# Final routed-expert combine split into an early lower-slot gather and a late upper-slot gather

A Trainium2 kernel in raw Bass, reviewed for correctness before it was run.

## The reference

~~~python
import numpy as np
import jax
import jax.numpy as jnp
def _softmax(x, axis=-1):
    return jax.nn.softmax(x, axis=axis)
def _gelu(x):
    return jax.nn.gelu(x, approximate=True)
def _silu(x):
    return jax.nn.silu(x)
def _sigmoid(x):
    return jax.nn.sigmoid(x)
def _layernorm(x, axis=-1, eps=1e-05):
    m = jnp.mean(x, axis=axis, keepdims=True)
    v = jnp.var(x, axis=axis, keepdims=True)
    return (x - m) / jnp.sqrt(v + eps)
def _scatter_add(tgt, idx, src, axis=0):
    return tgt.at[idx].add(src)
def _segment_sum(src, seg, n):
    return jax.ops.segment_sum(src, seg, n)
kernel_name = 'mk_flamingo_gated_d2_seqx_r4_5ebe53'
def setup_inputs(seed: int=0):
    np.random.seed(seed)
    _w = jnp.asarray
    def _rec_inputs():
        import jax
        import jax.numpy as jnp
        _rk = jax.random.key(seed)
        x = -0.000125 + 0.9999 * jax.random.normal(jax.random.fold_in(_rk, 1), (4, 512, 512), jnp.float32)
        _lenS = 512 - jax.random.randint(jax.random.fold_in(_rk, 7), (4,), 0, max(1, 512 // 4) + 1, jnp.int32)
        _lenS2 = 512 - jax.random.randint(jax.random.fold_in(_rk, 8), (4,), 0, max(1, 512 // 4) + 1, jnp.int32)
        itok_BxS_13_99985 = jax.random.randint(jax.random.fold_in(_rk, 11), (4, 512), 13, 99986, jnp.int32)
        _ctx_2048P = jax.random.normal(jax.random.fold_in(_rk, 12), (4, 16, 512), jnp.float32)
        _ctx_2048c = jax.random.dirichlet(jax.random.fold_in(_rk, 512), 0.3 * jnp.ones((16,), jnp.float32), (4, 512))
        _ctx_2048t = jnp.einsum('bsk,bkd->bsd', _ctx_2048c, _ctx_2048P)
        _ctx_2048t = _ctx_2048t * jax.lax.rsqrt(jnp.mean(jnp.square(_ctx_2048t)) + 1e-12) * 0.953939
        ctx_2048 = 6.82029e-06 + 0.0200006 * (_ctx_2048t + 0.3 * jax.random.normal(jax.random.fold_in(_rk, 612), (4, 512, 512), jnp.float32))
        _g = jax.random.normal(jax.random.fold_in(_rk, 9001), (2, 2), jnp.float32)
        _g = jnp.sign(_g) * jnp.maximum(jnp.abs(_g), 1.0) + (_g == 0) * 1.0
        g_xattn = _g[0]
        g_ffn = _g[1]
        return (x, itok_BxS_13_99985, ctx_2048, g_xattn, g_ffn)
    x, itok_BxS_13_99985, ctx_2048, g_xattn, g_ffn = _rec_inputs()
    def _L0_xattn_setup():
        import jax, jax.numpy as jnp
        import numpy as np
        B, S, D = (4, 1024, 512)
        E = 4
        F = 2048 // E
        VOCAB = 25000
        key = jax.random.key(seed)
        k1, k2, k3, k4, k5 = jax.random.split(key, 5)
        hidden_states = jax.random.normal(k1, (B, S, D), dtype=jnp.float32)
        token_ids = jax.random.randint(k2, (B, S), 0, VOCAB, dtype=jnp.int64)
        Wg = jax.random.normal(k3, (E, F, D), dtype=jnp.float32) * 0.02
        Wu = jax.random.normal(k4, (E, F, D), dtype=jnp.float32) * 0.02
        Wd = jax.random.normal(k5, (E, D, F), dtype=jnp.float32) * 0.02
        return {'hidden_states': hidden_states, 'token_ids': token_ids, 'Wg': Wg, 'Wu': Wu, 'Wd': Wd}
    _L0_xattn_all = _L0_xattn_setup()
    _L0_xattn_in = {k: v for k, v in _L0_xattn_all.items() if k in ()}
    del _L0_xattn_all
    def _L0_ffn_setup():
        import jax, jax.numpy as jnp
        import numpy as np
        HIDDEN = 512
        INTER = 2048
        SCALE = 64.0
        def fwht(x):
            orig_shape = x.shape
            n = orig_shape[-1]
            x = x.reshape(-1, n)
            h = 1
            while h < n:
                x = x.reshape(-1, n // (2 * h), 2, h)
                a, b = (x[:, :, 0, :], x[:, :, 1, :])
                x = jnp.stack([a + b, a - b], axis=2).reshape(-1, n)
                h *= 2
            return (x / jnp.sqrt(jnp.asarray(n, x.dtype))).reshape(orig_shape)
        key = jax.random.key(seed)
        ks = jax.random.split(key, 8)
        inp = jax.random.normal(ks[0], (4, 512, HIDDEN), dtype=jnp.float32)
        SU_ug = jnp.where(jax.random.bernoulli(ks[1], 0.5, (HIDDEN,)), 1.0, -1.0).astype(jnp.float32)
        SU_dp = jnp.where(jax.random.bernoulli(ks[2], 0.5, (INTER,)), 1.0, -1.0).astype(jnp.float32)
        Wscale_ug = jax.random.uniform(ks[3], (2 * INTER,), jnp.float32, 0.5, 1.5)
        Wscale_dp = jax.random.uniform(ks[4], (HIDDEN,), jnp.float32, 0.5, 1.5)
        W_up = jax.random.normal(ks[5], (INTER, HIDDEN), dtype=jnp.float32) * 0.02
        W_gate = jax.random.normal(ks[6], (INTER, HIDDEN), dtype=jnp.float32) * 0.02
        W_down = jax.random.normal(ks[7], (HIDDEN, INTER), dtype=jnp.float32) * 0.02
        return {'input': inp, 'SU_ug': SU_ug, 'SU_dp': SU_dp, 'Wscale_ug': Wscale_ug, 'Wscale_dp': Wscale_dp, 'W_up': W_up, 'W_gate': W_gate, 'W_down': W_down}
    _L0_ffn_all = _L0_ffn_setup()
    _L0_ffn_in = {k: v for k, v in _L0_ffn_all.items() if k in ('SU_ug', 'SU_dp', 'Wscale_ug', 'Wscale_dp', 'W_up', 'W_gate', 'W_down')}
    del _L0_ffn_all
    def _L1_xattn_setup():
        import jax, jax.numpy as jnp
        import numpy as np
        B_DIM, T_DIM, C_DIM = (16, 256, 512)
        def _wkv(w, u, k, v):
            Bn, Tn, Cn = k.shape
            NEG_INF = jnp.float32(-1e+38)
            def step(carry, kv_t):
                p, q, o = carry
                kt, vt = kv_t
                no = jnp.maximum(o, u + kt)
                A = jnp.exp(o - no)
                E = jnp.exp(u + kt - no)
                y = (A * p + E * vt) / (A * q + E)
                no2 = jnp.maximum(w + o, kt)
                A2 = jnp.exp(w + o - no2)
                E2 = jnp.exp(kt - no2)
                return ((A2 * p + E2 * vt, A2 * q + E2, no2), y)
            init = (jnp.zeros((Bn, Cn), k.dtype), jnp.zeros((Bn, Cn), k.dtype), jnp.full((Bn, Cn), NEG_INF, k.dtype))
            kT = jnp.moveaxis(k, 1, 0)
            vT = jnp.moveaxis(v, 1, 0)
            _, yT = jax.lax.scan(step, init, (kT, vT))
            return jnp.moveaxis(yT, 0, 1)
        key = jax.random.key(seed)
        k1, k2, k3, k4 = jax.random.split(key, 4)
        w = -jnp.exp(jax.random.normal(k1, (C_DIM,), jnp.float32))
        u = jax.random.normal(k2, (C_DIM,), jnp.float32)
        k = jax.random.normal(k3, (B_DIM, T_DIM, C_DIM), jnp.float32)
        v = jax.random.normal(k4, (B_DIM, T_DIM, C_DIM), jnp.float32)
        return {'B': B_DIM, 'T': T_DIM, 'C': C_DIM, 'w': w, 'u': u, 'k': k, 'v': v}
    _L1_xattn_all = _L1_xattn_setup()
    _L1_xattn_in = {k: v for k, v in _L1_xattn_all.items() if k in ('w', 'u')}
    del _L1_xattn_all
    def _L1_ffn_setup():
        import jax, jax.numpy as jnp
        import numpy as np
        BS, SLEN, DIM, HID, E, TOPK = (4, 512, 512, 448, 8, 2)
        key = jax.random.key(seed)
        ks = jax.random.split(key, 9)
        s = 0.02
        return {'x': jax.random.normal(ks[0], (BS, SLEN, DIM), jnp.float32), 'gate_w': jax.random.normal(ks[1], (DIM, E), jnp.float32) * s, 'w1': jax.random.normal(ks[2], (E, DIM, HID), jnp.float32) * s, 'w2': jax.random.normal(ks[3], (E, HID, DIM), jnp.float32) * s, 'w3': jax.random.normal(ks[4], (E, DIM, HID), jnp.float32) * s, 'sw1': jax.random.normal(ks[5], (DIM, HID), jnp.float32) * s, 'sw2': jax.random.normal(ks[6], (HID, DIM), jnp.float32) * s, 'sw3': jax.random.normal(ks[7], (DIM, HID), jnp.float32) * s, 'expert_bias': jnp.zeros((E,), jnp.float32)}
    _L1_ffn_all = _L1_ffn_setup()
    _L1_ffn_in = {k: v for k, v in _L1_ffn_all.items() if k in ('gate_w', 'w1', 'w2', 'w3', 'sw1', 'sw2', 'sw3', 'expert_bias')}
    del _L1_ffn_all
    return {'x': x, 'itok_BxS_13_99985': itok_BxS_13_99985, 'ctx_2048': ctx_2048, 'g_xattn': g_xattn, 'g_ffn': g_ffn, 'L0_ffn_SU_ug': _L0_ffn_in['SU_ug'], 'L0_ffn_SU_dp': _L0_ffn_in['SU_dp'], 'L0_ffn_Wscale_ug': _L0_ffn_in['Wscale_ug'], 'L0_ffn_Wscale_dp': _L0_ffn_in['Wscale_dp'], 'L0_ffn_W_up': _L0_ffn_in['W_up'], 'L0_ffn_W_gate': _L0_ffn_in['W_gate'], 'L0_ffn_W_down': _L0_ffn_in['W_down'], 'L1_xattn_w': _L1_xattn_in['w'], 'L1_xattn_u': _L1_xattn_in['u'], 'L1_ffn_gate_w': _L1_ffn_in['gate_w'], 'L1_ffn_w1': _L1_ffn_in['w1'], 'L1_ffn_w2': _L1_ffn_in['w2'], 'L1_ffn_w3': _L1_ffn_in['w3'], 'L1_ffn_sw1': _L1_ffn_in['sw1'], 'L1_ffn_sw2': _L1_ffn_in['sw2'], 'L1_ffn_sw3': _L1_ffn_in['sw3'], 'L1_ffn_expert_bias': _L1_ffn_in['expert_bias']}
def reference(x, itok_BxS_13_99985, ctx_2048, g_xattn, g_ffn, L0_ffn_SU_ug, L0_ffn_SU_dp, L0_ffn_Wscale_ug, L0_ffn_Wscale_dp, L0_ffn_W_up, L0_ffn_W_gate, L0_ffn_W_down, L1_xattn_w, L1_xattn_u, L1_ffn_gate_w, L1_ffn_w1, L1_ffn_w2, L1_ffn_w3, L1_ffn_sw1, L1_ffn_sw2, L1_ffn_sw3, L1_ffn_expert_bias):
    import jax
    import jax.numpy as jnp
    def _L0_xattn_ref(hidden_states, token_ids, Wg, Wu, Wd):
        import jax, jax.numpy as jnp
        import numpy as np
        B, S, D = (4, 1024, 512)
        E = 4
        F = 2048 // E
        VOCAB = 25000
        tokens_per_expert = VOCAB // E
        tid = jnp.clip(token_ids, 0, VOCAB - 1)
        expert_ids = jnp.minimum(tid // tokens_per_expert, E - 1)
        out = jnp.zeros_like(hidden_states)
        for e in range(E):
            g = jax.nn.silu(jnp.einsum('bsd,fd->bsf', hidden_states, Wg[e]))
            u = jnp.einsum('bsd,fd->bsf', hidden_states, Wu[e])
            y = jnp.einsum('bsf,df->bsd', g * u, Wd[e])
            out = jnp.where((expert_ids == e)[..., None], y, out)
        return out
    def _L0_ffn_ref(input, SU_ug, SU_dp, Wscale_ug, Wscale_dp, W_up, W_gate, W_down):
        import jax, jax.numpy as jnp
        import numpy as np
        HIDDEN = 512
        INTER = 2048
        SCALE = 64.0
        def fwht(x):
            orig_shape = x.shape
            n = orig_shape[-1]
            x = x.reshape(-1, n)
            h = 1
            while h < n:
                x = x.reshape(-1, n // (2 * h), 2, h)
                a, b = (x[:, :, 0, :], x[:, :, 1, :])
                x = jnp.stack([a + b, a - b], axis=2).reshape(-1, n)
                h *= 2
            return (x / jnp.sqrt(jnp.asarray(n, x.dtype))).reshape(orig_shape)
        n = SU_ug.shape[0]
        x = input.reshape(-1, n)
        x = fwht(x * SU_ug) / SCALE
        x_up = x @ W_up.T * (Wscale_ug[:INTER] * SCALE)
        x_gate = x @ W_gate.T * (Wscale_ug[INTER:] * SCALE)
        x = jax.nn.silu(x_gate) * x_up
        x = fwht(x * SU_dp) / SCALE
        x = x @ W_down.T * (Wscale_dp * SCALE)
        return x.reshape(input.shape)
    def _L1_xattn_ref(B, T, C, w, u, k, v):
        import jax, jax.numpy as jnp
        import numpy as np
        B_DIM, T_DIM, C_DIM = (16, 256, 512)
        def _wkv(w, u, k, v):
            Bn, Tn, Cn = k.shape
            NEG_INF = jnp.float32(-1e+38)
            def step(carry, kv_t):
                p, q, o = carry
                kt, vt = kv_t
                no = jnp.maximum(o, u + kt)
                A = jnp.exp(o - no)
                E = jnp.exp(u + kt - no)
                y = (A * p + E * vt) / (A * q + E)
                no2 = jnp.maximum(w + o, kt)
                A2 = jnp.exp(w + o - no2)
                E2 = jnp.exp(kt - no2)
                return ((A2 * p + E2 * vt, A2 * q + E2, no2), y)
            init = (jnp.zeros((Bn, Cn), k.dtype), jnp.zeros((Bn, Cn), k.dtype), jnp.full((Bn, Cn), NEG_INF, k.dtype))
            kT = jnp.moveaxis(k, 1, 0)
            vT = jnp.moveaxis(v, 1, 0)
            _, yT = jax.lax.scan(step, init, (kT, vT))
            return jnp.moveaxis(yT, 0, 1)
        return _wkv(w, u, k, v)
    def _L1_ffn_ref(x, gate_w, w1, w2, w3, sw1, sw2, sw3, expert_bias):
        import jax, jax.numpy as jnp
        import numpy as np
        BS, SLEN, DIM, HID, E, TOPK = (4, 512, 512, 448, 8, 2)
        bs, slen, dim = x.shape
        T = bs * slen
        xf = x.reshape(T, dim)
        scores = jax.nn.softmax((xf @ gate_w).astype(jnp.float32), axis=-1)
        _, sel = jax.lax.top_k(scores + expert_bias[None, :], TOPK)
        top_scores = jnp.take_along_axis(scores, sel, axis=1)
        flat_sel = sel.reshape(-1)
        counts = jnp.bincount(flat_sel, length=E).astype(jnp.int32)
        order = jnp.argsort(flat_sel, stable=True)
        top_scores_sorted = top_scores.reshape(-1)[order]
        token_idx = order // TOPK
        routed_in = xf[token_idx] * top_scores_sorted[:, None]
        h = jax.nn.silu(jax.lax.ragged_dot(routed_in, w1, counts)) * jax.lax.ragged_dot(routed_in, w3, counts)
        routed_out = jax.lax.ragged_dot(h, w2, counts)
        out = jax.nn.silu(xf @ sw1) * (xf @ sw3) @ sw2
        out = out.at[token_idx].add(routed_out)
        return out.reshape(bs, slen, dim)
    x = x + jnp.tanh(g_xattn[0]) * _L0_xattn_ref(_layernorm(x, axis=-1), itok_BxS_13_99985, ctx_2048, ctx_2048, ctx_2048)
    x = x + jnp.tanh(g_ffn[0]) * _L0_ffn_ref(_layernorm(x, axis=-1), L0_ffn_SU_ug, L0_ffn_SU_dp, L0_ffn_Wscale_ug, L0_ffn_Wscale_dp, L0_ffn_W_up, L0_ffn_W_gate, L0_ffn_W_down)
    x = x + jnp.tanh(g_xattn[1]) * _L1_xattn_ref(4, 512, 512, L1_xattn_w, L1_xattn_u, _layernorm(x, axis=-1), ctx_2048)
    x = x + jnp.tanh(g_ffn[1]) * _L1_ffn_ref(_layernorm(x, axis=-1), L1_ffn_gate_w, L1_ffn_w1, L1_ffn_w2, L1_ffn_w3, L1_ffn_sw1, L1_ffn_sw2, L1_ffn_sw3, L1_ffn_expert_bias)
    return x
_drawn_inputs = setup_inputs
def setup_inputs(seed=0):
    import zlib
    import numpy as np
    out = dict(_drawn_inputs(seed))
    spreads = {'g_ffn': (-1.0, 0.6), 'L1_ffn_expert_bias': (0.0, 0.8)}
    factors = {'L1_xattn_w': 8.0,
     'L1_xattn_u': 8.0,
     'L1_ffn_gate_w': 8.0,
     'L1_ffn_w1': 8.0,
     'L1_ffn_w2': 8.0,
     'L1_ffn_w3': 8.0,
     'L1_ffn_sw1': 8.0,
     'L1_ffn_sw2': 8.0,
     'L1_ffn_sw3': 8.0}
    for name, (base, spread) in spreads.items():
        noise = np.random.default_rng([zlib.crc32(name.encode()), seed]).standard_normal(out[name].shape)
        drawn = base * np.exp(spread * noise) if base else spread * noise
        out[name] = jnp.asarray(drawn.astype(out[name].dtype))
    for name, factor in factors.items():
        out[name] = (out[name] * factor).astype(out[name].dtype)
    return out
~~~

## The kernel before

This version passed the check below.

Parts that the change does not touch are left out, as marked.

~~~python
import concourse.bass as bass
from concourse import mybir
from contextlib import ExitStack
ALU = mybir.AluOpType
ACT = mybir.ActivationFunctionType
AX = mybir.AxisListType
F32 = mybir.dt.float32
F32R = mybir.dt.float32r
I32 = mybir.dt.int32
P = 128
D = 512
DC = D // P
TOK = 2048
TT = TOK // P
EPS = 1e-5
E0 = 4
VOCAB = 25000
NT0 = TT + E0 - 1
F0 = 2048
FC = F0 // P
FB = 256
NJ = F0 // FB
NB = 4
NK = F0 // P
NG = NB * NK
T_SUG, T_SDP, T_WUP, T_WGT, T_DEC, T_BON, T_ROWS = 0, 4, 20, 36, 52, 56, 60
NU = NB * DC
BIG = 34.0
LOWEST = -1.0e38
KEY_T, VALUE_T, BACK_T = (0, 2, 3, 5), (1, 3, 4, 6), (2, 4, 5, 7)
E1 = 8
HID = 448
HC = 4
HP = HID // HC
HELD = 8
NT1 = 2 * TT + E1 - 1
G_W = HID + E1
W_1, W_3, W_2, W_W = 0, HC * G_W, HC * (G_W + HID), HC * (G_W + HID + D)
TURNS = [("up", t) for t in range(5)] + [
    ("up", 5), ("router", 8), ("up", 6), ("router", 9), ("up", 7), ("router", 10), ("up", 8), ("router", 11),
    ("up", 9), ("router", 12), ("router", 13), ("router", 14), ("router", 15)] + [("up", t) for t in range(10, TT)]
NTURN = len(TURNS)
MORE = NTURN - TT
C_ID, C_TRI, C_ONES, C_H, C_H4, C_H16, C_THR, C_IOTA = 0, 128, 256, 384, 512, 640, 768, 784
C_HALF = C_IOTA + 48
C_W = C_HALF + 4
def program(nc, x, tok, ctx, g_xattn, g_ffn, su_ug, su_dp, wscale_ug, wscale_dp, w_up, w_gate, w_down,
            wkv_w, wkv_u, gate_w, w1, w2, w3, sw1, sw2, sw3, expert_bias, consts, out):
    es = ExitStack()
    with es:
        def sem(name):
            return es.enter_context(nc.semaphore(name))
        bank = [es.enter_context(nc.psum_tensor(f"bank{i}", [P, 512], F32)) for i in range(8)]
        xs_dram = nc.dram_tensor("xs_sorted", ((NT0 + E0) * P, D), F32).ap()
        xs1_dram = nc.dram_tensor("xs1_sorted", (NT1 * P, D), F32).ap()
        y1_dram = nc.dram_tensor("y1_all", ((TT + NT1) * P, D), F32).ap()
        y_dram = nc.dram_tensor("y_sorted", (NT0 * P, D), F32).ap()
        gu_dram = nc.dram_tensor("gate_up_split", (NJ * 2 * P, 2048), F32).ap()
        dn_dram = nc.dram_tensor("down_split", (NJ * P, 2048), F32).ap()
# ... lines 60 to 67 left out
        cst = keep("cst", [P, C_W])
        gates = keep("gates", [P, 4])
        zero = keep("zero", [P, P])
        slot = keep("slot", [P, TT], I32)
# ... lines 72 to 78 left out
        rstd = keep("rstd", [P, TT])
        xres = keep("xres", [P, TT, D])
        Hr = keep("Hr", [P, P], F32R)
        lg = keep("lg", [P, TT, E1])
# ... lines 83 to 86 left out
        ground = top[0]
        def place(name, shape, at, dt=F32):
            return nc.alloc_sbuf_tensor_at(name, shape, dt, offset=ground + at)
        def run(at, *parts):
            made = []
            for part in parts:
                made.append(place(part[0], part[1], at, part[2] if len(part) > 2 else F32))
                size = 4
                for n in part[1][1:]:
# ... lines 96 to 98 left out
        KB = 1024
        RING, DOWN, WD16, WN, X_A, X_B, HIDDEN, XNB, WKV = (
            0, 32 * KB, 48 * KB, 80 * KB, 94464, 94464 + 16 * KB, 94464 + 32 * KB, 94464 + 44 * KB, 94464 + 46 * KB)
        W_AT = 3840
        xs0, xs1, xh0, xh1, xl0, xl1, sg0, sg1, mid0, mid1, hh0, hh1, hl0, hl1, ysb0, ysb1 = run(
            RING, ("xs0", [P, D]), ("xs1", [P, D]), ("xh0", [P, DC, P], F32R), ("xh1", [P, DC, P], F32R),
            ("xl0", [P, DC, P], F32R), ("xl1", [P, DC, P], F32R), ("sg0", [P, D]), ("sg1", [P, D]),
# ... lines 106 to 108 left out
        hh, hl, ysb = (hh0, hh1), (hl0, hl1), (ysb0, ysb1)
        xn = place("xn", [P, 4, D], RING + 20 * KB)
        nat = place("nat", [P, 2, DC, D], DOWN)
        wh = place("wh", [P, E0 * DC, D], X_A, F32R)
        wl = place("wl", [P, E0 * DC, D], X_A + 32 * KB, F32R)
        wdn, tok_sb, ge, mask, base, cmp, ntile, tend, tstart, tlast, tspare, tlast_i, tcmp, tex, tex_i, slot_f = run(
            X_A + 64 * KB, ("wdn", [P, 2, 8, P]), ("tok_sb", [P, TT], I32), ("ge", [P, TT + 1, E0 + 1]),
            ("mask", [P, TT + 1, E0]), ("base", [P, TT + 1, E0]), ("cmp", [P, E0, TT]), ("ntile", [P, E0]),
            ("tend", [P, E0]), ("tstart", [P, E0]), ("tlast", [P, E0]), ("tspare", [P, E0]), ("tlast_i", [P, E0], I32),
            ("tcmp", [P, 48, E0 - 1]), ("tex", [P, 48]), ("tex_i", [P, 48], I32), ("slot_f", [P, TT]))
        G = place("G", [P, 2, 2, 2, 2, DC, P], RING, F32R)
        DN = place("DN", [P, 2, 2, 2, D], DOWN, F32R)
        wd16 = place("wd16", [P, FC, D], WD16)
        wn0, wn1, wdt = run(WN, ("wn0", [P, 8, P]), ("wn1", [P, 8, P]), ("wdt", [P, 2, D]))
        wn = (wn0, wn1)
        xTh = [place(f"xTh{i}", [P, DC, 512], (X_A, X_B)[i], F32R) for i in range(2)]
        xTl = [place(f"xTl{i}", [P, DC, 512], (X_A, X_B)[i] + 8 * KB, F32R) for i in range(2)]
        bs0, bs1, bhh0, bhh1, bhl0, bhl1 = run(
            HIDDEN, ("bs0", [P, 512]), ("bs1", [P, 512]), ("bhh0", [P, 512], F32R), ("bhh1", [P, 512], F32R),
            ("bhl0", [P, 512], F32R), ("bhl1", [P, 512], F32R))
        bs, bhh, bhl = (bs0, bs1), (bhh0, bhh1), (bhl0, bhl1)
        xnb = place("xnb", [P, 4, P], XNB)
        yg = [place(f"yg{i}", [P, D], WKV + 2 * KB * i) for i in range(4)]
        xnf = place("xnf", [P, 4, D], WKV + 8 * KB)
        xnc, vnat, ce0, ce1, cev, cnum, cd, co, cp, cq = run(
            WKV, ("xnc", [P, 4, P]), ("vnat", [P, 4, P]), ("ce0", [P, 3, 512]), ("ce1", [P, 3, 512]), ("cev", [P, 512]),
            ("cnum", [P, 512]), ("cd", [P, 512]), ("co", [P, 513]), ("cp", [P, 513]), ("cq", [P, 513]))
        ce = (ce0, ce1)
        cy_b = place("cy_b", [P, 512], RING)
        W = place("W", [P, 2, 2, W_W], W_AT, F32R)
        Wh, Wl = W[:, :, 0, :], W[:, :, 1, :]
        wst0, xsd0, xsd1, dxh0, dxl0, dxh1, dxl1, dxh2, dxl2, dxh3, dxl3, dsg, dmid0, dmid1, dhh0, dhh1, dhl0, dhl1, dys0, dys1 = run(
            X_A, ("wst0", [P, 2048]), ("xsd0", [P, D]), ("xsd1", [P, D]), ("dxh0", [P, DC, P], F32R), ("dxl0", [P, DC, P], F32R),
            ("dxh1", [P, DC, P], F32R), ("dxl1", [P, DC, P], F32R), ("dxh2", [P, DC, P], F32R), ("dxl2", [P, DC, P], F32R),
            ("dxh3", [P, DC, P], F32R), ("dxl3", [P, DC, P], F32R), ("dsg", [P, HID]), ("dmid0", [P, HID]), ("dmid1", [P, HID]),
            ("dhh0", [HP, HC, P], F32R), ("dhh1", [HP, HC, P], F32R), ("dhl0", [HP, HC, P], F32R), ("dhl1", [HP, HC, P], F32R),
            ("dys0", [P, D]), ("dys1", [P, D]))
        xsd, dxh, dxl = (xsd0, xsd1), (dxh0, dxh1, dxh2, dxh3), (dxl0, dxl1, dxl2, dxl3)
        dmid, dhh, dhl, dys = (dmid0, dmid1), (dhh0, dhh1), (dhl0, dhl1), (dys0, dys1)
        wst1, wst2, row, sel1, mask1, base1, cmp1, nt1, tend1, tst1, tcmp1, tex1, tex1_i, tend1_i, slf, slw, slr, rsc = run(
            WKV, ("wst1", [P, 2048]), ("wst2", [P, 2048]), ("row", [P, 4, D]), ("sel1", [P, TT, E1]), ("mask1", [P, TT + 1, E1]),
            ("base1", [P, TT + 1, E1]), ("cmp1", [P, E1, TT]), ("nt1", [P, E1]), ("tend1", [P, E1]), ("tst1", [P, E1]),
            ("tcmp1", [P, 48, E1 - 1]), ("tex1", [P, 48]), ("tex1_i", [P, 48], I32), ("tend1_i", [P, E1], I32),
            ("slf", [P, 2, TT]), ("slw", [P, 2, TT], I32), ("slr", [P, 2, TT], I32), ("rsc", [P, 2, TT]))
        wst = (wst0, wst1, wst2)
        prob, pb, best, bix, bixf, tmp8, sel0, red = run(
            RING, ("prob", [P, TT, E1]), ("pb", [P, TT, E1]), ("best", [P, TT, 8]), ("bix", [P, TT, 8], mybir.dt.uint32),
            ("bixf", [P, TT, 8]), ("tmp8", [P, TT, E1]), ("sel0", [P, TT, E1]), ("red", [P, TT]))
        sel = (sel0, sel1)
        fin = place("fin", [P, 12, D], W_AT)
        ident = cst[:, C_ID:C_ID + P]
        tri = cst[:, C_TRI:C_TRI + P]
        ones = cst[:, C_ONES:C_ONES + P]
        s_cst = sem("s_cst")
        s_gl = sem("s_gl")
        s_x = [sem(f"s_xin{i}") for i in range(4)]
        s_ctx = [sem(f"s_ctx{i}") for i in range(E0)]
        s_zero = sem("s_zero")
        s_zeroed = sem("s_zeroed")
        s_gate = sem("s_gate")
        s_rt = sem("s_rt")
        s_rank = sem("s_rank")
        s_slot = sem("s_slot")
        s_var = sem("s_var")
        s_rstd = sem("s_rstd")
        s_xn = sem("s_xn")
        s_scat = [sem(f"s_scat{i}") for i in range(4)]
        s_wT = sem("s_wT")
        s_wh = sem("s_wh")
        s_wl = sem("s_wl")
        s_xs = [sem(f"s_xs{i}") for i in range(2)]
        s_xT = sem("s_xT")
        s_xh = sem("s_xh")
        s_xl = sem("s_xl")
        s_up = sem("s_up")
        s_sg = sem("s_sg")
        s_mid = sem("s_mid")
        s_mT = sem("s_mT")
        s_hh = sem("s_hh")
        s_hl = sem("s_hl")
        s_down = sem("s_down")
        s_y = sem("s_y")
        s_yst = [sem(f"s_yst{i}") for i in range(2)]
        s_yg = [sem(f"s_yg{i}") for i in range(4)]
        s_x1 = sem("s_x1")
        s_out = sem("s_out")
# ... lines 195 to 258 left out
        s_dy = sem("s_dy")
        s_dst = [sem(f"s_dst{i}") for i in range(2)]
        s_b8 = sem("s_b8")
        s_lp = sem("s_lp")
# ... lines 263 to 274 left out
        s_sha = sem("s_sha")
        s_fin = [sem(f"s_fin{i}") for i in range(6)]
        s_x4 = sem("s_x4")
        x_v = x.rearrange("b (i p) d -> p (b i) d", p=P)
        out_v = out.rearrange("b (i p) d -> p (b i) d", p=P)
# ... lines 280 to 285 left out
        def wait(eng, s, v):
            if not isinstance(v, int) or v > 0:
                eng.wait_ge(s, v)
        def f32(ap):
            return ap.bitcast(F32)
        def inside(t, lo, hi):
            return not isinstance(t, int) or lo <= t < hi
# ... lines 293 to 308 left out
        def _(sp):
# ... lines 310 to 318 left out
            for q in range(4):
                sp.dma_start(xres[:, 4 * q:4 * q + 4, :], x_v[:, 4 * q:4 * q + 4, :]).then_inc(s_x[q], 16)
            for e in range(2, E0):
                sp.wait_ge(s_wT, (e - 1) * DC)
# ... lines 323 to 326 left out
            def load(t, par):
                sp.dma_start(xs[par][:, :], xs_dram[bass.ds(t * P, P), :]).then_inc(s_xs[par], 16)
            load(0, 0)
            load(1, 1)
# ... lines 331 to 337 left out
            def step(t, par):
# ... lines 339 to 341 left out
                if inside(t - 2, 0, NT0):
                    sp.wait_ge(s_y, t - 1)
                    sp.dma_start(y_dram[bass.ds((t - 2) * P, P), :], ysb[par][:, :]).then_inc(s_yst[par], 16)
            step(0, 0)
            step(1, 1)
# ... lines 347 to 386 left out
            def load(t, par):
                sp.wait_ge(s_dxT, t + MORE - 1)
                sp.dma_start(xsd[par][:, :], xs1_dram[bass.ds((t - TT) * P, P), :]).then_inc(s_dxs[par], 16)
            def store(t, par):
                sp.wait_ge(s_dy, t + 1)
                sp.dma_start(y1_dram[bass.ds(t * P, P), :], dys[par][:, :]).then_inc(s_dst[par], 16)
            for t in range(TT - 2):
                store(t, t % 2)
# ... lines 395 to 402 left out
            for i in range(2):
                sp.wait_ge(s_dst[i], 16 * TT // 2)
            def pair(t):
                for i in range(2):
                    load(t + i + 2, i)
                    store(t + i - 2, i)
            with sp.Fori(TT + 2, TT + 1 + 2 * TT, 2) as t:
                sp.wait_ge(s_sha, t - TT)
                sp.dma_start(row[:, 0, :], y1_dram[bass.ds((t - TT - 2) * (P // 2), P), :]).then_inc(s_shl, 16)
                pair(t)
            for t in range(TT + 2 + 2 * TT, TT + NT1 - 4, 2):
# ... lines 414 to 417 left out
            for t in range(0, TT, 2):
                sp.wait_ge(s_x4, t + 2)
                sp.dma_start(out_v[:, t:t + 2, :], xres[:, t:t + 2, :]).then_inc(s_out, 16)
            sp.wait_ge(s_out, 16 * TT // 2)
        @block.gpsimd
        def _(pool):
# ... lines 424 to 449 left out
            for q in range(NB):
                for i in range(4 * q, 4 * q + 4):
# ... lines 452 to 455 left out
                    pool.indirect_dma_start(yg[i % 4][:, :], None, y_dram,
                                            bass.IndirectOffsetOnAxis(ap=slot[:, i:i + 1], axis=0))\
                        .then_inc(s_yg[i % 4], 16)
            inv_std(4 + NB - 1, NB - 1)
            def w_part(idx, p):
                if isinstance(idx, int) and idx == 0:
                    return shared_part[p]
                w, q = ((w1, P), (w3, P), (w2, HP))[p]
                return w[bass.ds(idx - 1, 1), :, :].rearrange("e (k p) n -> p (e k) n", p=q)
            places = [0]
            def alone(idx):
# ... lines 467 to 540 left out
            def finish(n):
# ... lines 542 to 545 left out
                wait(pool, s_cr, n)
                pool.tensor_tensor(c_out(n)[:, :], cnum[:, :], ce[n % 2][:, 2, :], ALU.mult).then_inc(s_cy, 1)
            values(0)
            count = 8
            for b in range(1, NB):
# ... lines 551 to 559 left out
                for c in range(DC):
# ... lines 561 to 564 left out
                    if b == 1 and c < 3:
                        pool.dma_start(xs1_dram.rearrange("(q p r) (a d) -> q p (r a) d", p=P, q=3, d=P)[c],
                                       zero[:, :].unsqueeze(1).broadcast_to([P, NT1 // 3 * DC, P])).then_inc(s_zeroed, 16)
                    if b == 3 and c < 3:
                        shared_low(c)
# ... lines 570 to 581 left out
                if n == NU - DC:
                    pool.wait_ge(s_bd, NG)
                    for p in range(3):
                        w_high(1, p, 0)
                finish(n)
                if n == NU - DC:
                    inv_std(count + 1, NB - 2)
            pool.wait_ge(s_co, NU)
            for p in range(1, 3):
                w_raw(1, p)
            inv_std(count + 2, NB - 1)
            for p in range(3):
                w_low(1, p, 0)
                w_raw(2, p)
            pool.wait_ge(s_slot1, 1)
            for t in range(TT):
                for k in range(2):
                    n = 2 * t + k
                    pool.wait_ge(s_row, n + 1)
                    pool.indirect_dma_start(xs1_dram, bass.IndirectOffsetOnAxis(ap=slw[:, k, t:t + 1], axis=0),
                                            row[:, n % 4, :], None).then_inc(s_rsc[n % 4], 16)
            w_all(2, 1, TT, TT)
            def w_next(idx, slot, more=True):
                last = pool.value_load(tend1_i[0:1, bass.ds(idx - 3, 1)], min_val=1, max_val=NT1)
                w_all(idx, slot, last + TT, last + TT, more)
            with pool.Fori(3, E1 - 2, 2) as idx:
                w_next(idx, 0)
                w_next(idx + 1, 1)
            w_next(E1 - 1, 0)
            w_next(E1, 1, False)
            for i in range(2):
                pool.wait_ge(s_dst[i], 16 * ((TT + NT1 + 1 - i) // 2))
            for t in range(TT):
                if t >= 6:
                    pool.wait_ge(s_x4, t - 5)
                for k in range(2):
                    pool.indirect_dma_start(fin[:, 2 * (t % 6) + k, :], None, y1_dram,
                                            bass.IndirectOffsetOnAxis(ap=slr[:, k, t:t + 1], axis=0))\
                        .then_inc(s_fin[t % 6], 16)
        @block.scalar
        def _(act):
            act.dma_start(gates_raw[:, 0:2], g_xattn.rearrange("(a n) -> a n", a=1).broadcast_to([P, 2])).then_inc(s_gl, 16)
            act.dma_start(gates_raw[:, 2:4], g_ffn.rearrange("(a n) -> a n", a=1).broadcast_to([P, 2])).then_inc(s_gl, 16)
            act.dma_start(wrow[:, :], wscale_dp.rearrange("(a n) -> a n", a=1).broadcast_to([P, D])).then_inc(s_wrow, 16)
            act.wait_ge(s_gl, 32)
            act.activation(gates[:, :], gates_raw[:, :], ACT.Tanh).then_inc(s_gate, 1)
            act.wait_ge(s_tabT, 1)
            act.activation(tab[:, :], bank[4][:, 0:T_ROWS], ACT.Copy).then_inc(s_tabc, 1)
            act.wait_ge(s_tabc, 1)
            act.mul(tab[:, T_SUG:T_SDP], tab[:, T_SUG:T_SDP], float(D) ** -0.5).then_inc(s_tabc, 1)
            act.mul(tab[:, T_SDP:T_WUP], tab[:, T_SDP:T_WUP], float(F0) ** -0.5).then_inc(s_tabc, 1)
            act.wait_ge(s_wrow, 16)
            act.wait_ge(s_gate, 1)
            act.mul(wrow[:, :], wrow[:, :], gates[:, 2:3]).then_inc(s_tabc, 1)
            act.activation(Hr[:, :], cst[:, C_H:C_H + P], ACT.Copy).then_inc(s_tabc, 1)
            for j in range(E0 * DC):
                act.wait_ge(s_wT, j + 1)
                act.activation(wh[:, j, :], bank[6 + j % 2][:, :], ACT.Copy).then_inc(s_wh, 1)
            def x_high(t, par):
                act.wait_ge(s_xT, t + 1)
                if inside(t - 2, 0, NT0):
                    act.wait_ge(s_up, t - 1)
                act.activation(xh[par][:, :, :].rearrange("p k n -> p (k n)"), bank[0][:, :], ACT.Copy).then_inc(s_xh, 1)
            def step(t, par):
                if inside(t + 1, 0, NT0):
                    x_high(t + 1, 1 - par)
                if inside(t, 0, NT0):
                    act.wait_ge(s_up, t + 1)
                    if inside(t - 2, 0, NT0):
# ... lines 651 to 769 left out
            def d_y(t, par):
                act.wait_ge(s_dd, t + 1)
                if not isinstance(t, int) or t >= 2:
                    act.wait_ge(s_dst[par], 16 * (t // 2) if isinstance(t, int) else (t - par) * 8)
                act.activation(dys[par][:, :], bank[4][:, :], ACT.Copy).then_inc(s_dy, 1)
            d_x_up(0, 0)
# ... lines 776 to 814 left out
            T = TT + NT1 - 1
# ... lines 816 to 822 left out
        def _(pe):
# ... lines 824 to 1189 left out
            T = TT + NT1 - 1
# ... lines 1191 to 1197 left out
        def _(dve):
# ... lines 1199 to 1205 left out
            for e in range(E0 + 1):
                last = dve.tensor_scalar(ge[:, 0:TT, e], tok_sb[:, :], float(e * (VOCAB // E0)) if 0 < e < E0 else (-3.0e9 if e == 0 else 3.0e9),
                                         None, ALU.is_ge)
            last.then_inc(s_gate, 1)
            dve.wait_ge(s_gate, 2)
            chain(dve.tensor_tensor(mask[:, 0:TT, :], ge[:, 0:TT, 0:E0], ge[:, 0:TT, 1:E0 + 1], ALU.subtract))
# ... lines 1212 to 1247 left out
            for i in range(TT):
# ... lines 1249 to 1251 left out
                dve.tensor_scalar(xn[:, i % 4, :], xres[:, i, :], mv[:, i, 0:1], rstd[:, i:i + 1],
                                  ALU.subtract, ALU.mult).then_inc(s_xn, 1)
                dve.wait_ge(s_wh, i + 1)
                dve.tensor_tensor(wl[:, i, :], bank[6 + i % 2][:, :], f32(wh[:, i, :]), ALU.subtract).then_inc(s_wl, 1)
# ... lines 1256 to 1262 left out
            def step(t, par):
                if inside(t + 1, 0, NT0):
                    x_low(t + 1, 1 - par)
                if inside(t, 0, NT0):
                    dve.wait_ge(s_sg, t + 1)
                    if inside(t - 2, 0, NT0):
                        dve.wait_ge(s_mT, t - 1)
                    dve.tensor_tensor(mid[par][:, :], bank[2 + par][:, :], sg[par][:, :], ALU.mult).then_inc(s_mid, 1)
                if inside(t - 1, 0, NT0):
                    dve.wait_ge(s_hh, t)
# ... lines 1273 to 1282 left out
            def residual(q):
                for i in range(4 * q, 4 * q + 4):
                    dve.wait_ge(s_yg[i % 4], 16 * (i // 4 + 1))
                    dve.scalar_tensor_tensor(out=xres[:, i, :], in0=yg[i % 4][:, :], scalar=gates[:, 0:1], in1=xres[:, i, :],
                                             op0=ALU.mult, op1=ALU.add).then_inc(s_x1, 1)
                    dve.wait_ge(s_x1, i + 1)
                    last = dve.bn_stats(stats[:, i, :], xres[:, i, :])
                chain(last)
                deviations(q)
            def normal(b, c):
# ... lines 1293 to 1295 left out
                for i in range(4):
                    t = 4 * b + i
                    dve.tensor_scalar(xnb[:, i, :], xres[:, t, c * P:(c + 1) * P], mv[:, t, 0:1], rstd[:, t:t + 1],
                                      ALU.subtract, ALU.mult).then_inc(s_xnb, 1)
            def turn_low(b, c, bk):
                dve.wait_ge(s_bTh, DC * b + c + 1)
                dve.scalar_tensor_tensor(out=xTl[b % 2][:, c, :], in0=bank[bk][:, :], scalar=tab[:, T_SUG + c:T_SUG + c + 1],
                                         in1=f32(xTh[b % 2][:, c, :]), op0=ALU.mult, op1=ALU.subtract).then_inc(s_bTl, 1)
            def mixed_low(b, c, bk):
                dve.wait_ge(s_hxh, DC * b + c + 1)
# ... lines 1306 to 1311 left out
            def down_scale(j, f, bk):
                dve.wait_ge(s_pw, 2 * j + f + 1)
                wait(dve, s_wdl, 2 * j)
                dve.scalar_tensor_tensor(out=wdt[:, f, :], in0=bank[bk][:, :], scalar=tab[:, T_SDP + 2 * j + f:T_SDP + 2 * j + f + 1],
                                         in1=wrow[:, :], op0=ALU.mult, op1=ALU.mult).then_inc(s_wdt, 1)
            def down_low(j):
                for f in range(2):
                    dve.wait_ge(s_wdh, 2 * j + f + 1)
                    dve.tensor_tensor(DN[:, j % 2, f, 1, :], wdt[:, f, :], f32(DN[:, j % 2, f, 0, :]), ALU.subtract).then_inc(s_wdl, 1)
            def hidden(g):
                dve.wait_ge(s_gu, g + 1)
                dve.wait_ge(s_bs, g + 1)
                dve.scalar_tensor_tensor(out=bs[g % 2][:, :], in0=bank[1][:, :], scalar=tab[:, T_WUP + g % NK:T_WUP + g % NK + 1],
                                         in1=bs[g % 2][:, :], op0=ALU.mult, op1=ALU.mult).then_inc(s_bh, 1)
            def hidden_low(g):
                dve.wait_ge(s_bhh, g + 1)
                dve.tensor_tensor(bhl[g % 2][:, :], bs[g % 2][:, :], f32(bhh[g % 2][:, :]), ALU.subtract).then_inc(s_bhl, 1)
            def add_batch(b):
                for i in range(4):
                    if i < 3:
                        dve.wait_ge(s_fa, 3 * b + i + 1)
                    else:
                        dve.wait_ge(s_bd, NK * b + NK)
                    dve.tensor_tensor(xres[:, 4 * b + i, :], bank[2 + i][:, :], xres[:, 4 * b + i, :], ALU.add).then_inc(s_acc, 1)
            def norm(out_ap, in_ap, t, scale):
                return dve.tensor_scalar(out_ap, in_ap, mv[:, t, 0:1], scale, ALU.subtract, ALU.mult)
            def c_norm(n, count):
# ... lines 1339 to 1341 left out
                for i in range(4):
                    t = 4 * b + i
                    last = norm(xnc[:, i, :], xres[:, t, c * P:(c + 1) * P], t, rstd[:, t:t + 1])
                last.then_inc(s_cxn, 1)
            def front(n):
                decay = tab[:, T_DEC + n % DC:T_DEC + n % DC + 1]
# ... lines 1348 to 1353 left out
            def sums(n):
# ... lines 1355 to 1362 left out
                wait(dve, s_cy, n)
                dve.tensor_tensor(cnum[:, :], bank[7][:, :], e[:, 2, :], ALU.mult).then_inc(s_cn, 1)
                chain(dve.tensor_tensor(e[:, 2, :], e[:, 2, :], cq[:, 0:512], ALU.add))
            def invert(n):
                e = ce[n % 2]
                dve.reciprocal(e[:, 2, :], e[:, 2, :]).then_inc(s_cd, 1)
            def add_out(n, bk):
# ... lines 1370 to 1372 left out
                dve.scalar_tensor_tensor(out=x_part, in0=bank[bk][:, :].rearrange("p (i c) -> p i c", i=4), scalar=gates[:, 1:2],
                                         in1=x_part, op0=ALU.mult, op1=ALU.add).then_inc(s_co, 1)
            def d_xn(q, count=0):
                kind, t = TURNS[q]
                wait(dve, s_rstd, count)
                wait(dve, s_dxT, q - 1)
                norm(xsd[q % 2][:, :], xres[:, t, :], t, rstd[:, t:t + 1]).then_inc(s_dxn, 1)
            dve.wait_ge(s_tabc, 4)
            gu_low(0, 0, (6, 7))
# ... lines 1382 to 1384 left out
            for i in range(4):
                norm(xnf[:, i, :], xres[:, i, :], i, rstd[:, i:i + 1]).then_inc(s_xnb, 1)
            for c in range(DC):
                turn_low(0, c, 2 + c)
# ... lines 1389 to 1393 left out
            for g in range(NG):
# ... lines 1395 to 1424 left out
                if b > 0:
                    if k == 0:
                        if b == 1:
# ... lines 1428 to 1430 left out
                            chain(dve.tensor_tensor(wub[:, :], tab[:, T_DEC:T_BON], tab[:, T_BON:T_ROWS], ALU.add))
                            chain(dve.tensor_scalar(wlim[:, :], wub[:, :], -1.0, BIG, ALU.mult, ALU.add))
                        add_batch(b - 1)
                    if k == 1:
# ... lines 1435 to 1464 left out
            def d_mul(t, par, shared):
                dve.wait_ge(s_dsg, t + 1)
                wait(dve, s_dmT, t - 1)
                if shared and t < HELD:
                    dve.tensor_copy(lg[:, t, :], bank[2][:, HID:G_W]).then_inc(s_lg, 1)
                dve.tensor_tensor(dmid[par][:, :], bank[3][:, 0:HID], dsg[:, :], ALU.mult).then_inc(s_dmid, 1)
            def d_hid(t, par):
                dve.wait_ge(s_dhh, t + 1)
                dve.tensor_tensor(dhl[par][:, :, :].rearrange("p k n -> p (k n)"), bank[1][0:HP, :],
                                  f32(dhh[par][:, :, :]).rearrange("p k n -> p (k n)"), ALU.subtract).then_inc(s_dhl, 1)
            def per_token(ap):
                return ap.unsqueeze(2).broadcast_to([P, TT, E1])
            def scores():
                dve.wait_ge(s_lp, TT - HELD)
# ... lines 1479 to 1482 left out
                dve.wait_ge(s_b8, 16)
                chain(dve.tensor_reduce(red[:, :], lg[:, :, :], AX.X, ALU.max))
                dve.tensor_tensor(lg[:, :, :], lg[:, :, :], per_token(red[:, :]), ALU.subtract).then_inc(s_lg, 1)
                dve.wait_ge(s_ex8, 1)
                chain(dve.tensor_reduce(red[:, :], prob[:, :, :], AX.X, ALU.add))
                chain(dve.reciprocal(red[:, :], red[:, :]))
                chain(dve.tensor_tensor(prob[:, :, :], prob[:, :, :], per_token(red[:, :]), ALU.mult))
                chain(dve.tensor_tensor(pb[:, :, :], prob[:, :, :], bias8[:, :].unsqueeze(1).broadcast_to([P, TT, E1]), ALU.add))
                for t in range(TT):
                    last = dve.max(best[:, t, :], pb[:, t, :])
                chain(last)
            def choice():
                for t in range(TT):
                    last = dve.max_index(bix[:, t, :], best[:, t, :], pb[:, t, :])
                chain(last)
                chain(dve.tensor_copy(bixf[:, :, :], bix[:, :, :]))
                count = cst[:, C_IOTA:C_IOTA + E1].unsqueeze(1).broadcast_to([P, TT, E1])
                for k in range(2):
                    last = dve.tensor_tensor(sel[k][:, :, :], per_token(bixf[:, :, k]), count, ALU.is_equal)
                chain(last)
                dve.tensor_tensor(mask1[:, 0:TT, :], sel[0][:, :, :], sel[1][:, :, :], ALU.add).then_inc(s_mask1, 1)
                for k in range(2):
                    chain(dve.tensor_tensor(tmp8[:, :, :], sel[k][:, :, :], prob[:, :, :], ALU.mult))
                    chain(dve.tensor_reduce(rsc[:, k, :], tmp8[:, :, :], AX.X, ALU.add))
                    chain(dve.tensor_tensor(rsc[:, k, :], rsc[:, k, :], rstd[:, :], ALU.mult))
            def places():
                dve.wait_ge(s_rank1, 1)
                chain(dve.tensor_copy(base1[:, :, :].rearrange("p i e -> p (i e)"), bank[5][:, 0:(TT + 1) * E1]))
                chain(dve.tensor_tensor(cmp1[:, :, :], base1[:, TT, :].unsqueeze(2).broadcast_to([P, E1, TT]),
                                        cst[:, C_THR:C_THR + TT].unsqueeze(1).broadcast_to([P, E1, TT]), ALU.is_gt))
                chain(dve.tensor_reduce(nt1[:, :], cmp1[:, :, :], AX.X, ALU.add))
                chain(dve.tensor_scalar(nt1[:, :], nt1[:, :], 1.0, None, ALU.max))
                chain(dve.tensor_tensor_scan(tend1[:, :], ones[:, 0:E1], nt1[:, :], 0.0, ALU.mult, ALU.add))
                chain(dve.tensor_tensor(tst1[:, :], tend1[:, :], nt1[:, :], ALU.subtract))
                chain(dve.tensor_scalar(tst1[:, :], tst1[:, :], float(P), None, ALU.mult))
                chain(dve.tensor_tensor(base1[:, 0:TT, :], base1[:, 0:TT, :], tst1[:, :].unsqueeze(1).broadcast_to([P, TT, E1]), ALU.add))
                for k in range(2):
                    chain(dve.tensor_tensor(tmp8[:, :, :], base1[:, 0:TT, :], sel[k][:, :, :], ALU.mult))
                    chain(dve.tensor_reduce(slf[:, k, :], tmp8[:, :, :], AX.X, ALU.add))
                chain(dve.tensor_copy(slw[:, :, :], slf[:, :, :]))
                chain(dve.tensor_scalar(slf[:, :, :], slf[:, :, :], float(TOK), None, ALU.add))
                chain(dve.tensor_copy(slr[:, :, :], slf[:, :, :]))
                chain(dve.tensor_copy(tend1_i[:, :], tend1[:, :]))
                chain(dve.tensor_tensor(tcmp1[:, :, :], cst[:, C_IOTA:C_IOTA + 48].unsqueeze(2).broadcast_to([P, 48, E1 - 1]),
                                        tend1[:, 0:E1 - 1].unsqueeze(1).broadcast_to([P, 48, E1 - 1]), ALU.is_ge))
                chain(dve.tensor_reduce(tex1[:, :], tcmp1[:, :, :], AX.X, ALU.add))
                dve.tensor_copy(tex1_i[:, :], tex1[:, :]).then_inc(s_slot1, 1)
            rows_done = [0]
            def rows(count):
                for n in range(rows_done[0], rows_done[0] + count):
                    t, k = divmod(n, 2)
                    wait(dve, s_rsc[n % 4], 16 * (n // 4))
                    norm(row[:, n % 4, :], xres[:, t, :], t, rsc[:, k, t:t + 1]).then_inc(s_row, 1)
                rows_done[0] += count
            d_x_shared("up", 0)
            add_batch(NB - 1)
            dve.wait_ge(s_acc, 4 * NB)
            statistics(NB - 1)
            for t in range(TT):
                if HELD - 4 < t <= HELD:
                    r = t + 3
                    dve.wait_ge(s_lp, r - HELD + 1)
                    dve.tensor_copy(lg[:, r, :], bank[5][:, (r - HELD) * E1:(r - HELD + 1) * E1]).then_inc(s_lr, 1)
                if t + 1 < TT:
                    d_x_shared("up", t + 1)
                if t in KEY_T:
                    c_norm(NU - DC + KEY_T.index(t), 14)
                if t in VALUE_T:
                    sums(NU - DC + VALUE_T.index(t))
                if t == 2:
                    dve.wait_ge(s_co, NU - DC)
                    statistics(NB - 2)
# ... lines 1555 to 1582 left out
                if t > HELD + 2 and t + 1 < TT:
                    rows(3)
            d_hid(TT - 1, 1)
            rows(4)
            d_x(TT + MORE, 0)
            d_x(TT + 1 + MORE, 1)
            d_mul(TT, 0, False)
            d_x(TT + 2 + MORE, 0)
            d_mul(TT + 1, 1, False)
            d_hid(TT, 0)
            def pair(t):
                for i in range(2):
                    d_x(t + i + 1 + MORE, 1 - i)
                    d_mul(t + i, i, False)
                    d_hid(t + i - 1, 1 - i)
            xres_flat = xres[:, :, :].rearrange("p t d -> p (t d)")
            dve.sem_inc(s_sha, 2)
            with dve.Fori(TT + 2, TT + 1 + 2 * TT, 2) as t:
                pair(t)
                here = xres_flat[:, bass.ds((t - TT - 2) * (D // 2), D)]
                dve.wait_ge(s_shl, (t - TT) * 8)
                dve.scalar_tensor_tensor(out=here, in0=row[:, 0, :], scalar=gates[:, 3:4], in1=here,
                                         op0=ALU.mult, op1=ALU.add).then_inc(s_sha, 2)
            for t in range(TT + 2 + 2 * TT, TT + NT1 - 2, 2):
                pair(t)
            T = TT + NT1 - 1
            d_mul(T, T % 2, False)
            d_hid(T - 1, (T - 1) % 2)
            d_hid(T, T % 2)
            dve.wait_ge(s_sha, 2 * TT + 2)
            for t in range(TT):
                dve.wait_ge(s_fin[t % 6], 32 * (t // 6 + 1))
                for k in range(2):
                    last = dve.scalar_tensor_tensor(out=xres[:, t, :], in0=fin[:, 2 * (t % 6) + k, :], scalar=gates[:, 3:4],
                                                    in1=xres[:, t, :], op0=ALU.mult, op1=ALU.add)
                    if k < 1:
                        chain(last)
                last.then_inc(s_x4, 1)
def shape_constants():
    import numpy as np
    def had(n):
        h = np.ones((1, 1), np.float32)
        while h.shape[0] < n:
            h = np.block([[h, h], [h, -h]])
        return h
    c = np.zeros((P, C_W), np.float32)
    c[:, C_ID:C_ID + P] = np.eye(P)
    c[:, C_TRI:C_TRI + P] = np.triu(np.ones((P, P)), 1)
    c[:, C_ONES:C_ONES + P] = 1.0
    c[:, C_H:C_H + P] = had(P)
    c[:, C_H4:C_H4 + P] = np.kron(np.eye(32), had(4))
    c[:, C_H16:C_H16 + P] = np.kron(np.eye(8), had(16))
    c[:, C_THR:C_THR + 16] = P * np.arange(16)
    c[:, C_IOTA:C_IOTA + 48] = np.arange(48)
    c[:, C_HALF:C_HALF + 4] = -0.5
    return c
_INS = ['x', 'itok_BxS_13_99985', 'ctx_2048', 'g_xattn', 'g_ffn',
        'L0_ffn_SU_ug', 'L0_ffn_SU_dp', 'L0_ffn_Wscale_ug', 'L0_ffn_Wscale_dp', 'L0_ffn_W_up', 'L0_ffn_W_gate', 'L0_ffn_W_down',
        'L1_xattn_w', 'L1_xattn_u', 'L1_ffn_gate_w', 'L1_ffn_w1', 'L1_ffn_w2', 'L1_ffn_w3',
        'L1_ffn_sw1', 'L1_ffn_sw2', 'L1_ffn_sw3', 'L1_ffn_expert_bias']
def kernel(**inputs):
    import numpy as _np
    import concourse.bacc as _bacc
    from concourse import mybir as _mybir
    from concourse.bass_utils import run_bass_kernel_spmd as _run
    nc = _bacc.Bacc("TRN2", target_bir_lowering=False, num_devices=1)
    arrays, args = {}, []
    for name in _INS:
        a = _np.ascontiguousarray(inputs[name])
        arrays[f"in_{name}"] = a
        args.append(nc.dram_tensor(f"in_{name}", a.shape, _mybir.dt.from_np(a.dtype), kind="ExternalInput").ap())
    arrays["shape_constants"] = shape_constants()
    args.append(nc.dram_tensor("shape_constants", (P, C_W), F32, kind="ExternalInput").ap())
    args.append(nc.dram_tensor("out_0", (4, 512, D), F32, kind="ExternalOutput").ap())
# ... lines 1657 to 1660 left out
~~~

## The change

Each token's two routed rows are ordered by slot, so the smaller slot always lies in a tile of one of the first seven routed experts. As soon as those tiles are stored, GpSimd gathers all sixteen lower rows into the weight slot that the seventh expert has freed, while the eighth expert is still computing. Only the upper rows are gathered after the last store. DVE adds the lower rows in one pass and the upper rows in a second pass that feeds the output stores, so the kernel's tail is shorter.

~~~diff
--- before.py
+++ after.py
@@ -154,9 +154,9 @@
         prob, pb, best, bix, bixf, tmp8, sel0, red = run(
             RING, ("prob", [P, TT, E1]), ("pb", [P, TT, E1]), ("best", [P, TT, 8]), ("bix", [P, TT, 8], mybir.dt.uint32),
             ("bixf", [P, TT, 8]), ("tmp8", [P, TT, E1]), ("sel0", [P, TT, E1]), ("red", [P, TT]))
         sel = (sel0, sel1)
-        fin = place("fin", [P, 12, D], W_AT)
+        fin_low, fin_high = run(W_AT, ("fin_low", [P, TT, D]), ("fin_high", [P, 6, D]))
         ident = cst[:, C_ID:C_ID + P]
         tri = cst[:, C_TRI:C_TRI + P]
         ones = cst[:, C_ONES:C_ONES + P]
         s_cst = sem("s_cst")
@@ -608,17 +608,21 @@
                 w_next(idx, 0)
                 w_next(idx + 1, 1)
             w_next(E1 - 1, 0)
             w_next(E1, 1, False)
+            last = pool.value_load(tend1_i[0:1, E1 - 2:E1 - 1], min_val=1, max_val=NT1 - 1)
+            pool.wait_ge(s_dst[0], (last + TT + 1) * 8)
+            pool.wait_ge(s_dst[1], (last + TT) * 8)
+            for t in range(TT):
+                pool.indirect_dma_start(fin_low[:, t, :], None, y1_dram,
+                                        bass.IndirectOffsetOnAxis(ap=slr[:, 0, t:t + 1], axis=0)).then_inc(s_yg[t % 4], 16)
             for i in range(2):
                 pool.wait_ge(s_dst[i], 16 * ((TT + NT1 + 1 - i) // 2))
             for t in range(TT):
                 if t >= 6:
                     pool.wait_ge(s_x4, t - 5)
-                for k in range(2):
-                    pool.indirect_dma_start(fin[:, 2 * (t % 6) + k, :], None, y1_dram,
-                                            bass.IndirectOffsetOnAxis(ap=slr[:, k, t:t + 1], axis=0))\
-                        .then_inc(s_fin[t % 6], 16)
+                pool.indirect_dma_start(fin_high[:, t % 6, :], None, y1_dram,
+                                        bass.IndirectOffsetOnAxis(ap=slr[:, 1, t:t + 1], axis=0)).then_inc(s_fin[t % 6], 16)
         @block.scalar
         def _(act):
             act.dma_start(gates_raw[:, 0:2], g_xattn.rearrange("(a n) -> a n", a=1).broadcast_to([P, 2])).then_inc(s_gl, 16)
             act.dma_start(gates_raw[:, 2:4], g_ffn.rearrange("(a n) -> a n", a=1).broadcast_to([P, 2])).then_inc(s_gl, 16)
@@ -1520,9 +1524,10 @@
                     chain(dve.tensor_tensor(tmp8[:, :, :], base1[:, 0:TT, :], sel[k][:, :, :], ALU.mult))
                     chain(dve.tensor_reduce(slf[:, k, :], tmp8[:, :, :], AX.X, ALU.add))
                 chain(dve.tensor_copy(slw[:, :, :], slf[:, :, :]))
                 chain(dve.tensor_scalar(slf[:, :, :], slf[:, :, :], float(TOK), None, ALU.add))
-                chain(dve.tensor_copy(slr[:, :, :], slf[:, :, :]))
+                chain(dve.tensor_tensor(slr[:, 0, :], slf[:, 0, :], slf[:, 1, :], ALU.min))
+                chain(dve.tensor_tensor(slr[:, 1, :], slf[:, 0, :], slf[:, 1, :], ALU.max))
                 chain(dve.tensor_copy(tend1_i[:, :], tend1[:, :]))
                 chain(dve.tensor_tensor(tcmp1[:, :, :], cst[:, C_IOTA:C_IOTA + 48].unsqueeze(2).broadcast_to([P, 48, E1 - 1]),
                                         tend1[:, 0:E1 - 1].unsqueeze(1).broadcast_to([P, 48, E1 - 1]), ALU.is_ge))
                 chain(dve.tensor_reduce(tex1[:, :], tcmp1[:, :, :], AX.X, ALU.add))
@@ -1609,16 +1614,18 @@
             d_mul(T, T % 2, False)
             d_hid(T - 1, (T - 1) % 2)
             d_hid(T, T % 2)
             dve.wait_ge(s_sha, 2 * TT + 2)
+            for i in range(4):
+                dve.wait_ge(s_yg[i], 2 * 16 * TT // 4)
             for t in range(TT):
-                dve.wait_ge(s_fin[t % 6], 32 * (t // 6 + 1))
-                for k in range(2):
-                    last = dve.scalar_tensor_tensor(out=xres[:, t, :], in0=fin[:, 2 * (t % 6) + k, :], scalar=gates[:, 3:4],
-                                                    in1=xres[:, t, :], op0=ALU.mult, op1=ALU.add)
-                    if k < 1:
-                        chain(last)
-                last.then_inc(s_x4, 1)
+                last = dve.scalar_tensor_tensor(out=xres[:, t, :], in0=fin_low[:, t, :], scalar=gates[:, 3:4],
+                                                in1=xres[:, t, :], op0=ALU.mult, op1=ALU.add)
+            chain(last)
+            for t in range(TT):
+                dve.wait_ge(s_fin[t % 6], 16 * (t // 6 + 1))
+                dve.scalar_tensor_tensor(out=xres[:, t, :], in0=fin_high[:, t % 6, :], scalar=gates[:, 3:4],
+                                         in1=xres[:, t, :], op0=ALU.mult, op1=ALU.add).then_inc(s_x4, 1)
 def shape_constants():
     import numpy as np
     def had(n):
         h = np.ones((1, 1), np.float32)
~~~

## The check

The check is the build for the chip, then a run in the instruction-level simulator with its race detector on. The run must end, and the outputs must be finite and agree with the reference within bounds. The ways it can end:

A. it passes
B. a data race: two accesses to the same memory (SBUF, PSUM or DRAM) that nothing orders, a PSUM bank conflict among them
C. a semaphore race: a wait that different increments can meet, or an increment or clear that is not ordered with a wait and can change what the wait sees
D. deadlock or hang: instructions wait on each other for ever, whether the build finds the cycle, the simulator stops, or the run times out
E. NaN or inf turns up in an output or on the way
F. wrong values: finite, but they differ from the reference by more than the check allows
G. a read of memory that was never written or still holds another tile's data, or an access out of bounds
H. the build refuses the kernel: no space, an operand or instruction that the hardware rules do not allow, or a check of the builder such as low-precision accumulation
I. the chip stops the program with an error

## The review, before the run

**Space.** `W` starts at 3840 and takes 2·2·5664·4 = 90624 bytes, so weight slot 0 holds 45312. `fin_low` is 16·2048 = 32768 and `fin_high` is 6·2048 = 12288. Together they take 45056, so both stay inside slot 0. The calls `w_next(E1 - 1, 0)` and `w_next(E1, 1, False)` put expert index 7 in slot 0 and index 8 in slot 1. Padding tiles also resolve to index 8, because `tcmp1` compares only seven ends.

**When slot 0 is free.** `w_next` reads entry `idx - 3`, the end of expert `idx - 2`. Entry `E1 - 2` = 6 is therefore the end of index 7. Let L = last + 16. A tile reaches `s_dst` through `s_dd`, `s_dy` and the SP store, so a stored tile has finished its matmuls.
- L even: the even tiles below L give 8L and the wait asks for 8L+8. The odd tiles give 8L and the wait asks for 8L.
- L odd: the even tiles give 8(L+1) and the wait is equal to it. The odd tiles give 8L−8 and the wait asks for 8L.

One wait always falls half-way into a 16-step, so it also needs part of tile L's store. This is only stricter. `d_y` waits for store t−2 before it refills `dys[par]`, so each semaphore has one store in flight and half of L's count implies every earlier store of that parity.

**Reachability.** Every expert has at least one tile and the total is at most 39, so last lies in 7..38 and L ≤ 54. Tile 54 exists. The largest wait is 55·8 = 440, against a final count of 448. Index 8's weights are prepared earlier in Pool's program, so waiting for tile L closes no cycle.

**Which rows are read.** The two chosen experts differ and slots ascend by expert. The smaller slot therefore belongs to index 7 or lower, in a tile below L that is already stored. No gathered row is unwritten or still being written.

**slr.** Slots plus 2048 stay below 7040, exact in fp32, and converting to int32 on the write of a `tensor_tensor` is ordinary. `slf` is chained before the min and max, and `s_slot1` follows both. Swapping a token's two rows only reorders a sum.

**Semaphores.**
- `s_yg[i]` ends its first use at 64. Four more gathers bring it to 128, and the wait is `2 * 16 * TT // 4` = 128, the full total, so four gathers in flight per semaphore are harmless. The old waits (at most 64) precede the new increments through `s_slot1`.
- `s_fin[t % 6]` gets 16 per use and is waited at `16 * (t // 6 + 1)`.
- `fin_high[:, t % 6, :]` is refilled after `s_x4` ≥ t−5, which means the add of t−6 has completed.
- `s_x4` still counts one per t, as SP's `t + 2` expects.

**xres.** The shared adds are closed by `s_sha`. The lower adds touch separate tokens, and `chain(last)` closes them before the upper pass, the same idiom as after `dve.max`.

**Least trusted place.** The early gathers name the whole of `y1_dram` as their source while SP may still be storing tiles after L, and nothing orders the two. The actual rows are disjoint. A detector that charged an indirect DMA with its whole tensor would report a race here. Against that, the passing version keeps up to four `xs1_dram` scatters in flight at once. The Trainium skill page "DMA: Bandwidth & Descriptors" says DMAs on one queue are not ordered by that queue. Whole-tensor accounting would likely have objected to those scatters already. That evidence is good but not conclusive, since a detector could treat one queue as in-order.

Chances: A 0.70, B 0.18, C 0.03, D 0.02, E 0.01, F 0.02, G 0.02, H 0.02, I 0.00.

Forecast: A

## The result

The version failed with a semaphore race.

~~~text
SemaphoreRace: Pool (I-11531) waits for semaphore $226 s_dst0 >= 424, which can be met part-way through SP (I-627) (incremented it to 400), SP (I-635) (incremented it to 416), SP (I-639) (incremented it to 432): on hardware the wait may pass before all of it has landed.
~~~

## The repair

A later version passed the same check. Against the failing version:

~~~diff
--- before.py
+++ after.py
@@ -604,20 +604,22 @@
             def w_next(idx, slot, more=True):
                 last = pool.value_load(tend1_i[0:1, bass.ds(idx - 3, 1)], min_val=1, max_val=NT1)
                 w_all(idx, slot, last + TT, last + TT, more)
             with pool.Fori(3, E1 - 2, 2) as idx:
                 w_next(idx, 0)
                 w_next(idx + 1, 1)
             w_next(E1 - 1, 0)
             w_next(E1, 1, False)
             last = pool.value_load(tend1_i[0:1, E1 - 2:E1 - 1], min_val=1, max_val=NT1 - 1)
-            pool.wait_ge(s_dst[0], (last + TT + 1) * 8)
-            pool.wait_ge(s_dst[1], (last + TT) * 8)
+            half = (last + TT + 1) // 2
+            for i in range(2):
+                pool.wait_ge(s_dst[i], half * 16)
+                alone(None)
             for t in range(TT):
                 pool.indirect_dma_start(fin_low[:, t, :], None, y1_dram,
                                         bass.IndirectOffsetOnAxis(ap=slr[:, 0, t:t + 1], axis=0)).then_inc(s_yg[t % 4], 16)
             for i in range(2):
                 pool.wait_ge(s_dst[i], 16 * ((TT + NT1 + 1 - i) // 2))
             for t in range(TT):
                 if t >= 6:
                     pool.wait_ge(s_x4, t - 5)
                 pool.indirect_dma_start(fin_high[:, t % 6, :], None, y1_dram,
~~~

## Why

**The fault** is in these two added lines:

`pool.wait_ge(s_dst[0], (last + TT + 1) * 8)`
`pool.wait_ge(s_dst[1], (last + TT) * 8)`

Each store adds 16 to its semaphore: `.then_inc(s_dst[par], 16)`. A wait for a whole number of stores must therefore be a multiple of 16. Let L = last + TT. The two waits ask for 8(L+1) and 8L. L and L+1 are neighbours, so one of them is odd and its wait is an odd multiple of 8. This holds for every L, whatever the router chooses.

**The arithmetic of the message.** 424 = 8·53, so L + 1 = 53, L = 52 and last = 36. Even tiles run 0, 2, 4 and so on, so the store of even tile t brings `s_dst0` to 16(t/2 + 1). Tile 48 brings it to 400, tile 50 to 416 and tile 52 to 432. These are the three values in the message. The wait for 424 lies between 416 and 432, so it can be met while tile 52's increment of 16 is only partly in.

The Trainium skill page "DMA: Bandwidth & Descriptors" says that the 16 come from engines which finish independently. Only the full count means that the data has landed, and waits should be for multiples of 16. In the same run the other wait is 8·52 = 416, a whole number of stores. For an odd L the roles swap and the `s_dst[1]` wait is the one that falls half-way.

**The repair.** These lines remove the odd multiple of 8:

`half = (last + TT + 1) // 2`
`pool.wait_ge(s_dst[i], half * 16)`

- **L = 52:** half = 26 and both waits are 416. That is all 26 even and all 26 odd tiles below 52.
- **L odd, for example 53:** half = 27. The even wait is 432, which is the 27 even tiles below 53. The odd wait is also 432, which is the 26 odd tiles below 53 and the whole of tile 53.
- **Reach:** the largest L is 54, where half = 27. The 55 tiles hold 28 even and 27 odd ones, so both waits can be met.

For an even L the wait that fell half-way is lower than before, and for an odd L it is higher. In both cases it counts whole stores and still covers every tile below L. The bad wait is removed, not hidden. As the code reads, though, the old waits covered the same needed tiles (see the chip part).

**What has nothing to do with it.** The repair leaves these unchanged and passes: the `fin_low`/`fin_high` placement, the min and max into `slr`, the reuse of `s_yg`, the early gathers naming all of `y1_dram` while later stores may still run, and both DVE passes.

**What is not settled.** The repair also adds `alone(None)` after each wait. The body of `alone` is left out, and no run separates it from the rounding. The arithmetic explains the 424 and the increment to 432 without it. Whether the rounding alone would pass is not run. The message does not say why the checker lists the increments to 400 and 416 beside the one to 432.

## On a chip

Harm looks unlikely here. `d_y` refills `dys[par]` only after `s_dst[par]` has reached the full count of the earlier stores, so at 424 every even tile below 52 has landed and only tile 52 is partial, whose rows the early gather does not read. This rests on the code, with the calls of `d_y` among the lines left out, and on the skill page's account of the increments; nothing was run on a chip.

## The review in hindsight

The review found the exact spot and dismissed it: "One wait always falls half-way into a 16-step, so it also needs part of tile L's store. This is only stricter." It judged the wait by whether the needed data had landed, and on that the reasoning holds. It did not ask whether a wait met part-way through a DMA increment is allowed at all, although letter C names "a wait that different increments can meet". It gave C a chance of 0.03.

The code was enough to show it. 8L and 8(L+1) cannot both be multiples of 16. Other computed waits on DMA semaphores in the printed code stay whole, for example `(t - par) * 8` with t − par even, `(t - TT) * 8` in a loop of even t, and `16 * ((TT + NT1 + 1 - i) // 2)` a few lines below. Among the printed waits the new pair was the exception.

The place named as least trusted, the early gathers over all of `y1_dram`, was no fault, since the repaired version keeps them and passes. The work on space, slot order, `s_yg` and `s_fin` is supported by the same evidence. The reachable counts agree with the code, though the repaired version no longer uses those waits.

## What to carry to other kernels

When a wait on a DMA semaphore is computed from a run-time count, check that the value is a multiple of 16 for every parity of that count. A count split over two alternating semaphores and multiplied by 8 gives a multiple of 16 only when the count is even. For an odd count, check that the value is rounded so that each needed transfer is still counted, and that the semaphore can reach it. Here the checker rejected a wait that falls inside one transfer's increment although ordering elsewhere seems to make the data safe, so "only stricter" does not close the question.
